# A change to a kernel

A Trainium2 kernel in raw Bass. Each change is traced through the code before it is run; then its result is given, and at the end why.

## The inputs

From the reference program:

~~~python
kernel_name = 'mk_sandwich_d1_jaxref_r8_140a74'
~~~

The reference program's inputs, by name, type and shape:

~~~text
L0_attn_x: float32 [2, 1024, 128]
L0_attn_wq: float32 [128, 1024]
L0_attn_wk_down: float32 [128, 64]
L0_attn_wv_down: float32 [128, 64]
L0_attn_wk_up: float32 [32, 128]
L0_attn_wv_up: float32 [32, 128]
L0_attn_wo: float32 [1024, 128]
L0_ffn_gate_weight: float32 [32, 128]
L0_ffn_gate_bias: float32 [32]
L0_ffn_w_gate: float32 [32, 128, 64]
L0_ffn_w_up: float32 [32, 128, 64]
L0_ffn_w_down: float32 [32, 64, 128]
L0_ffn_shared_w_gate: float32 [128, 64]
L0_ffn_shared_w_up: float32 [128, 64]
L0_ffn_shared_w_down: float32 [64, 128]
L0_ffn_anchor_w_gate: float32 [16, 128, 32]
L0_ffn_anchor_w_up: float32 [16, 128, 32]
L0_ffn_anchor_w_down: float32 [16, 32, 128]
~~~

## The kernel

This version passes the check below. Parts that the changes do not touch are left out, as marked.

~~~python
from contextlib import ExitStack
import concourse.bass as bass
from concourse import mybir
ACT = mybir.ActivationFunctionType
ALU = mybir.AluOpType
AX = mybir.AxisListType
F32 = mybir.dt.float32
F32R = mybir.dt.float32r
BF16 = mybir.dt.bfloat16
U32 = mybir.dt.uint32
P = 128
B, T, D = 2, 1024, 128
HEADS, GROUPS, HD, LAT = 8, 2, 128, 32
REP = HEADS // GROUPS
CH = 512
TPC = CH // P
CPB = T // CH
NCH = B * CPB
NT = B * T // P
SCALE = HD ** -0.5
EPS = 1e-5
QROWS = 3 * LAT
SHIFTS = 2
KROWS = QROWS + SHIFTS
MASK = -1e30
E, EI = 32, 64
L, LI = 16, 32
SI = 64
EG, ETOP, GTOP = 4, 6, 2
# ... lines 30 to 39 left out
CHUNKS = [(b, c if b == 0 else CPB - 1 - c) for b in range(B) for c in range(CPB)]
CHUNK = [CPB * b + c for b, c in CHUNKS]
# ... lines 42 to 45 left out
QRING = 3
HRING = 3
# ... lines 48 to 50 left out
ROUTED = {k: n for n, k in enumerate(k for k in range(NU) if k % MT != SHARED)}
# ... lines 52 to 55 left out
def pack(cols):
    return 4 if cols == P else 2 if cols == 2 * P else 1
# ... lines 58 to 64 stand in the diff
    return out
def p1_cols(ev):
    _, n, i, j, h, wide = ev
# ... lines 68 to 73 stand in the diff
PE_DEPTH = 17
DMA_TRIP = 200
class Order:
    def __init__(self):
        self.steps = {}
        self.bank = {}
        self.before = {}
    def step(self, engine, ev, cost, rank, *after, bank=0, until=None):
        assert ev not in self.steps, ev
        self.steps[ev] = (engine, cost, rank, [a for a in after if a], bank, until)
    def settle(self):
        steps = self.steps
        left = {ev: len(set(s[3])) for ev, s in steps.items()}
        next_of = {}
# ... lines 88 to 94 stand in the diff
        for ev in steps:
            if not left[ev]:
# ... lines 97 to 107 left out
        while any(ready.values()):
            best = None
            for engine, found in ready.items():
                options = []
                for ev in found:
                    _, _, rank, after, width, _ = steps[ev]
# ... lines 114 to 122 left out
            at, _, ev = best
            assert at < 1 << 60, ev
            engine, cost, _, _, width, _ = steps[ev]
# ... lines 126 to 141 left out
def plan():
    o = Order()
    step = o.step
    def chunk_of(n):
# ... lines 146 to 164 stand in the diff
        step("PE", ("kproj", c), 70, rank, ("xT_lo", c), ("wkv_split",), bank=1, until=("k_lo", c))
        step("ACT", ("k_hi", c), 60, rank, ("kproj", c), fed.get(c - 1) and ("k_dma", c - 1))
# ... lines 167 to 169 left out
        step("ACT", ("v_copy", c), 45, rank + 0.3, ("vproj", c))
        fed[c] = True
# ... lines 172 to 183 stand in the diff
            rank = n + 0.9 * x / len(steps) + 0.9
# ... lines 185 to 191 stand in the diff
        step("ACT", ("shift_copy", n), 60, n + 1, ("shift", n), n >= 2 and ("s_dma", n - 2))
        step("SP", ("s_dma", n), 60, n + 1, ("shift_copy", n))
        steps = p2_steps(n)
        for x, ev in enumerate(steps):
            _, _, kt, j, w = ev
# ... lines 197 to 203 stand in the diff
                on, okt = KT_AT[old]
                done = ("ones", on, okt) if okt % 2 == 0 else ("add", on, okt, 1)
# ... lines 206 to 218 left out
    for m in range(NCH):
        rank = GROUPS * m + 3.6
# ... lines 221 to 228 left out
        pace = PACE if m else 0
        step("DVE", ("post_mom2", m), 126, rank, ("post_add", m))
# ... lines 231 to 239 stand in the diff
                 r == 16 and prior and ("post_cwT", m - 1))
        step("PE", ("post_cwT", m), 45, rank + pace * ROUTE_STEPS, ("route", m, ROUTE_STEPS - 1), bank=1, until=("cwT_copy", m))
        step("ACT", ("cwT_copy", m), 45, rank + pace * ROUTE_STEPS, ("post_cwT", m), prior and ("cwb", 0, m - 1), prior and ("cwb", 1, m - 1))
        for part in range(2):
# ... lines 244 to 251 left out
    last_exp = ("exp", *p2_steps(NB - 1)[-1][1:])
    for k in range(NU):
        m, t = divmod(k, MT)
        rank = 100 + k
# ... lines 256 to 270 left out
        rank = 100 + MT * m + MT + 1
# ... lines 272 to 280 left out
KT = {at: k for k, at in enumerate(KT_AT)}
PLACED, PLAN = plan()
# ... lines 283 to 302 stand in the diff
H_LO = count("DVE", "lo")
RSTD = count("POOL", "xn_rstd", "post_rstd", "post_rstd2", "fin_rstd")
ADD = count("POOL", "add")
MUL = count("POOL", "mul")
WSPLIT = count("POOL", "wsplit")
LN = {ev: k for k, ev in enumerate(MOM)}
# ... lines 309 to 315 stand in the diff
            return ctx.enter_context(nc.sbuf_tensor(name, shape, dt))
        def sem(name):
            return ctx.enter_context(nc.semaphore(name))
        x_sb = sb("x_sb", [P, NT, D])
        xT_hi = sb("xT_hi", [P, NT * P], F32R)
        xT_lo = sb("xT_lo", [P, NT * P], F32R)
        kst = sb("kst", [P, GROUPS, B * T], F32R)
        qst = sb("qst", [P, QRING, REP, CH], F32R)
        v_sb = sb("v_sb", [P, NT, GROUPS * LAT])
        q_hi = sb("q_hi", [P, CH], F32R)
        q_lo = sb("q_lo", [P, CH], F32R)
        ylat = sb("ylat", [P, GROUPS, CH])
        w_hi = sb("w_hi", [P, 2, MT, P], F32R)
        w_lo = sb("w_lo", [P, 2, MT, P], F32R)
# ... lines 330 to 340 stand in the diff
        gwT_hi = sb("gwT_hi", [P, E], F32R)
        gwT_lo = sb("gwT_lo", [P, E], F32R)
        bias = sb("bias", [P, E])
        ident = sb("ident", [P, P])
# ... lines 345 to 349 left out
        cwb = sb("cwb", [P, 2, 2, CH])
        anchor_lo = sb("anchor_lo", [P, L])
        lower = sb("lower", [P, EG, EG])
        half = sb("half", [P, 1])
# ... lines 354 to 360 left out
        mv = sb("mv", [P, len(MOM), TPC, 2])
        var_eps = sb("var_eps", [P, len(MOM), TPC])
        neg_mean = sb("neg_mean", [P, len(MOM), TPC])
        rstd = sb("rstd", [P, len(MOM), TPC])
        offset = sb("offset", [P, len(MOM), TPC])
        normed_x = sb("normed_x", [P, TPC, D])
# ... lines 367 to 374 left out
        rank = sb("rank", [P, TPC, EG])
# ... lines 376 to 390 left out
        h_hi = sb("h_hi", [P, HRING, CH], F32R)
        h_lo = sb("h_lo", [P, HRING, CH], F32R)
        oT = sb("oT", [P, KTBUF * REP - 3 * HRING, CH])[:, 0, :]
# ... lines 394 to 399 stand in the diff
        total = ctx.enter_context(nc.psum_tensor("total", [P, CH], F32))
        def bank(ev):
            return ps[:, BANK[ev], :]
# ... lines 403 to 406 left out
        def rows_of(c):
            return x_sb[:, TPC * c:TPC * c + TPC, :]
# ... lines 409 to 416 stand in the diff
        gu_w_in = sem("gu_w_in")
        down_w_in = sem("down_w_in")
        k_in = [sem(f"k_in{c}") for c in range(NCH)]
        q_in = [sem(f"q_in{r}") for r in range(QRING)]
        shift_in = [sem(f"shift_in{r}") for r in range(QRING)]
        y_stored = sem("y_stored")
        filled = sem("filled")
# ... lines 424 to 426 left out
        mom_ready = sem("mom_ready")
# ... lines 428 to 434 stand in the diff
        copied = sem("copied")
        hi_ready = sem("hi_ready")
        lo_ready = sem("lo_ready")
# ... lines 438 to 458 left out
        x_rows = x.rearrange("b t d -> (b t) d").rearrange("(n p) d -> p n d", p=P)
# ... lines 460 to 462 left out
        def _(sp):
            def load_inner(experts, anchors, *shared):
                sp.dma_start(w_raw[:, 0:ET, :], experts.rearrange("p (t c) -> p t c", c=P)).then_inc(gu_w_in, 16)
                sp.dma_start(w_raw[:, ET:ET + LT, :], anchors.rearrange("p (t c) -> p t c", c=P)).then_inc(gu_w_in, 16)
                for r, part in enumerate(shared):
                    sp.dma_start(w_raw[:, SHARED, SI * r:SI * r + SI], part).then_inc(gu_w_in, 16)
# ... lines 469 to 476 stand in the diff
                        sp.wait_ge(misc_full, max(MISC["am",], MISC["am2",]))
                        load_inner(w_gate, anchor_w_gate, shared_w_up, shared_w_gate)
                    elif a == 1:
                        sp.wait_ge(split_done, len(WSPLITS))
# ... lines 481 to 510 left out
        def _(pool):
            links = [0]
            def link(ins):
                links[0] += 1
                ins.then_inc(pool_link, 1)
                pool.wait_ge(pool_link, links[0])
            link(nc.gpsimd.memset(ident[:], 0.0))
            nc.gpsimd.affine_select(out=ident[:], in_=ident[:], compare_op=ALU.not_equal, fill=1.0, base=0,
                                    pattern=[[-1, P]], channel_multiplier=1).then_inc(identity, 1)
# ... lines 520 to 526 stand in the diff
                    nc.gpsimd.tensor_scalar(neg_mean[:, k], mv[:, k, :, 0], -1.0, None, ALU.mult)
                    link(nc.gpsimd.tensor_scalar(var_eps[:, k], mv[:, k, :, 1], EPS, None, ALU.add))
                    link(nc.gpsimd.tensor_tensor(rstd[:, k], var_eps[:, k], half[:].to_broadcast([P, TPC]), ALU.pow))
                    nc.gpsimd.tensor_tensor(offset[:, k], neg_mean[:, k], rstd[:, k], ALU.mult).then_inc(rstd_ready, 1)
# ... lines 531 to 562 left out
                    pool.wait_ge(exp_ready, max(EXP["exp", *e[1:]] for e in p2_steps(n) if e[2] == kt and e[3] // 2 <= part))
# ... lines 564 to 572 left out
                elif kind == "wsplit":
                    _, a, t = ev
# ... lines 575 to 591 left out
                elif kind == "mul":
# ... lines 593 to 595 left out
                    if t == 0:
                        pool.wait_ge(copied, max(COPIED["cwb_copy", part, m] for part in range(2)))
                    nc.gpsimd.tensor_tensor(silu[:, k % HRING, :], silu[:, k % HRING, :], cwb[:, m % 2, t // ET, :], ALU.mult).then_inc(scaled_ready, 1)
        @block.scalar
        def _(act):
# ... lines 601 to 620 stand in the diff
                            act.wait_ge(misc_full, MISC["post_T", ev[1] - 1])
                    elif kind == "post_nrm2":
                        src = rows_of(CHUNK[ev[1]])
                    else:
                        src = tiles(bank(("fin_T", ev[1])))
# ... lines 626 to 631 left out
                    last.then_inc(normed_ready, 1)
                elif kind in ("xT_hi", "post_T_hi"):
                    c = ev[1] if kind == "xT_hi" else CHUNK[ev[1]]
# ... lines 635 to 653 stand in the diff
                    nc.scalar.activation(m_sb[:].rearrange("p g d -> p (g d)"), bank(("am2",))[:, 0:GROUPS * D], ACT.Copy).then_inc(copied, 1)
                elif kind == "v_copy":
                    c = ev[1]
                    act.wait_ge(misc_full, MISC["vproj", c])
# ... lines 658 to 665 left out
                elif kind == "exp":
                    _, n, kt, j, w = ev
                    k = KT[n, kt]
                    full = ("p2", *ev[1:])
                    cols = CH - first_col(n, kt)
# ... lines 671 to 710 left out
                elif kind == "hi":
                    k = ev[1]
                    rows = P if k in ROUTED else SI
# ... lines 714 to 724 left out
        def _(dve):
            links = [0]
            def link(ins):
                links[0] += 1
                ins.then_inc(vec_link, 1)
                dve.wait_ge(vec_link, links[0])
            def moments(ev, src):
# ... lines 732 to 737 left out
                last.then_inc(mom_ready, 1)
            def halves(dst_hi, dst_lo, src):
                link(nc.vector.tensor_copy(dst_hi, src))
# ... lines 741 to 763 stand in the diff
                    nc.vector.tensor_tensor(xT_lo[:, cols_of(c)], bank((kind[:-3], ev[1])), xT_hi[:, cols_of(c)].bitcast(F32), ALU.subtract).then_inc(lo_ready, 1)
                elif kind == "k_lo":
                    c = ev[1]
                    dve.wait_ge(hi_ready, HI["k_hi", c])
                    nc.vector.tensor_tensor(k_lo[:], bank(("kproj", c))[0:GROUPS * LAT], k_hi[:].bitcast(F32), ALU.subtract).then_inc(lo_ready, 1)
# ... lines 769 to 771 left out
                    nc.vector.tensor_tensor(q_lo[:], bank(("proj", n)), q_hi[:].bitcast(F32), ALU.subtract).then_inc(lo_ready, 1)
                elif kind == "max":
                    _, n, i, j, h, w = ev
# ... lines 775 to 805 left out
                    moments(ev, tiles(bank(("post_out", ev[1]))))
# ... lines 807 to 811 left out
                    moments(ev, tiles(bank(("fin_T", ev[1]))))
# ... lines 813 to 883 left out
                elif kind == "h":
                    k = ev[1]
                    rows = P if k in ROUTED else SI
# ... lines 887 to 893 left out
                elif kind == "lo":
                    k = ev[1]
                    rows = P if k in ROUTED else SI
# ... lines 897 to 899 left out
        def _(pe):
            def bank_turn(ev):
                for user in BEFORE[ev]:
                    kind = user[0]
                    if kind == "p1":
                        pe.wait_ge(max_ready, MAX["max", *user[1:]])
                    elif kind == "p2":
                        pe.wait_ge(exp_ready, EXP["exp", *user[1:]])
                    elif kind in ("xT", "post_T"):
                        pe.wait_ge(lo_ready, LO[kind + "_lo", user[1]])
                    elif kind == "kproj":
                        pe.wait_ge(lo_ready, LO["k_lo", user[1]])
# ... lines 912 to 918 stand in the diff
                        pe.wait_ge(copied, COPIED["v_copy", user[1]])
                    elif kind == "shift":
                        pe.wait_ge(copied, COPIED["shift_copy", user[1]])
                    elif kind == "post_logits":
                        pe.wait_ge(copied, COPIED["post_tanh", user[1]])
                    elif kind == "post_cwT":
                        pe.wait_ge(copied, COPIED["cwT_copy", user[1]])
                    elif kind == "cwb":
                        pe.wait_ge(copied, COPIED["cwb_copy", *user[1:]])
                    elif kind == "post_out":
                        pe.wait_ge(normed_ready, NORMED["post_nrm", user[1]])
                    elif kind == "fin_T":
                        pe.wait_ge(normed_ready, NORMED["fin_nrm", user[1]])
                    elif kind == "g":
                        pe.wait_ge(silu_ready, SILU["silu", user[1]])
                    else:
                        pe.wait_ge(h_lo_ready, H_LO["lo", user[1]])
            def three(dst, lhs, rhs):
                nc.tensor.matmul(dst, lhs[0], rhs[0], start=True, stop=False)
# ... lines 938 to 955 stand in the diff
                        g, j = h // REP, h % REP
                        last = nc.tensor.matmul(bank(ev)[LAT * j:LAT * j + LAT, D * g:D * g + D], smallT[:, E:E + LAT], wo_sb[:, h, :], start=True, stop=True)
                    last.then_inc(misc_full, 1)
# ... lines 959 to 964 stand in the diff
                    last.then_inc(misc_full, 1)
                elif kind == "kproj":
                    c = ev[1]
                    pe.wait_ge(wkv_ready, 1)
                    pe.wait_ge(lo_ready, LO["xT_lo", c])
                    bank_turn(ev)
                    three(bank(ev), (wkv_hi[:], wkv_lo[:]), (xT_hi[:, cols_of(c)], xT_lo[:, cols_of(c)])).then_inc(misc_full, 1)
                elif kind == "vproj":
# ... lines 973 to 977 left out
                    for t in range(TPC):
                        cols = slice(CH * c + P * t, CH * c + P * t + P)
                        last = three(bank(ev)[:, GROUPS * LAT * t:GROUPS * LAT * (t + 1)], (xT_hi[:, cols], xT_lo[:, cols]), (wkv_hi[:, wv], wkv_lo[:, wv]))
                    last.then_inc(misc_full, 1)
                elif kind == "proj":
                    n = ev[1]
# ... lines 984 to 999 stand in the diff
                    keys = p1_cols(ev)
# ... lines 1001 to 1007 left out
                elif kind == "shift":
# ... lines 1009 to 1013 left out
                    last.then_inc(misc_full, 1)
                elif kind == "p2":
                    _, n, kt, j, w = ev
                    b, c, g = BLOCKS[n]
# ... lines 1018 to 1023 stand in the diff
                    last = nc.tensor.matmul(s, kst[0:KROWS, g, at:at + P], qst[0:KROWS, n % QRING, j:j + w, CH - cols:CH], start=True, stop=not diag)
# ... lines 1025 to 1027 left out
                elif kind == "pv":
                    _, n, kt = ev
                    b, c, g = BLOCKS[n]
                    cols = slice(first_col(n, kt), CH)
                    pe.wait_ge(exp_ready, max(EXP["exp", *e[1:]] for e in p2_steps(n) if e[2] == kt))
# ... lines 1033 to 1040 left out
                elif kind == "ones":
                    _, n, kt = ev
                    cols = slice(first_col(n, kt), CH)
# ... lines 1044 to 1050 left out
                elif kind == "post_out":
# ... lines 1052 to 1057 left out
                            last = nc.tensor.matmul(bank(ev)[:, D * t:D * t + D], ylat[:, g, P * t:P * t + P], m_sb[:, g, :], start=(g == 0), stop=(g == GROUPS - 1))
                    last.then_inc(misc_full, 1)
# ... lines 1060 to 1065 stand in the diff
                        last = three(bank(ev)[:, E * t:E * t + E], (xT_hi[:, cols], xT_lo[:, cols]), (gwT_hi[:], gwT_lo[:]))
                    last.then_inc(misc_full, 1)
# ... lines 1068 to 1074 left out
                elif kind == "cwb":
                    _, part, m = ev
# ... lines 1077 to 1080 left out
                elif kind == "g":
                    k = ev[1]
                    m, t = divmod(k, MT)
                    cols = cols_of(CHUNK[m])
# ... lines 1085 to 1090 left out
                elif kind == "u":
                    k = ev[1]
                    m, t = divmod(k, MT)
                    cols = cols_of(CHUNK[m])
# ... lines 1095 to 1097 left out
                elif kind == "down":
                    k = ev[1]
                    m, t = divmod(k, MT)
                    rows = P if k in ROUTED else SI
# ... lines 1102 to 1110 left out
                elif kind == "fin_T":
                    m = ev[1]
                    pe.wait_ge(copied, COPIED["fin_copy", m])
                    bank_turn(ev)
# ... lines 1115 to 1123 stand in the diff
    from concourse.bass_utils import run_bass_kernel_spmd
    def inner(w, q):
# ... lines 1126 to 1130 left out
    laid = {
# ... lines 1132 to 1141 left out
        "ffn_w_down": lambda w: outer(w, EQ),
        "ffn_anchor_w_down": lambda w: outer(w, LQ),
# ... lines 1144 to 1152 stand in the diff
    build(nc, *args)
    r = run_bass_kernel_spmd(nc, [arrays], core_ids=[0])
    return r.results[0]["result"]
~~~

## The check

Each version is built for the chip and then run in the instruction-level simulator with its race detector on. The run must end, and the outputs must be finite and agree with the reference within bounds. A version can fail by a data race, a semaphore race, a deadlock, NaN or inf, wrong values, a read of memory that it has not written, or a refusal by the build. The simulator fills memory that was never written with NaN and refuses most reads of bytes that still belong to an earlier tile. The race detector takes semaphore waits and drains, with what follows from them, as order. Queue order serves between TensorE's matmuls and transposes, except in the row-tile case below; on another engine it does not order a compute instruction's write after an earlier compute instruction's read, whatever the distance. It also counts as data races, when nothing orders them, two engines on one PSUM bank and 32-partition quadrant, reads included; two matmuls from different row tiles of one tiling mode into one bank and quadrant; and two Pool instructions in which different Q7 cores both read or both write the same 16 partitions, the cores being counted from each operand's start partition. A wait on an engine's compute instruction covers its earlier compute instructions. Most reads of SBUF or PSUM bytes last written under another tensor's name are refused, padding included.

## Change 1, to the kernel above

~~~diff
--- before.py
+++ after.py
@@ -58,7 +58,7 @@
 def p1_steps(n):
     c = BLOCKS[n][1]
     out = []
-    for i in range(TPC):
+    for i in range(TPC) if n else reversed(range(TPC)):
         own = pack(P * (i + 1))
         out += [("p1", n, i, j, 0, 1) for j in range(REP) if c]
         out += [("p1", n, i, j, c, own) for j in range(0, REP, own)]
@@ -68,6 +68,7 @@
     return CH if h < BLOCKS[n][1] else P * (i + 1)
 def p2_steps(n):
     return [("p2", n, kt, j, w) for kt in range(kts(n)) for w in [pack(CH - first_col(n, kt))] for j in range(0, REP, w)]
+WARM = 14
 LATE = 82
 PACE = 0.5
 HOP = 10
@@ -88,7 +89,7 @@
         for ev, s in steps.items():
             for a in set(s[3]):
                 next_of.setdefault(a, []).append(ev)
-        end, lists = {}, {"PE": [], "DVE": [], "ACT": [], "POOL": [], "SP": []}
+        end, lists = {}, {"PE": [], "DVE": [], "ACT": [], "POOL": [], "SP": [], "landing": []}
         free = dict.fromkeys(lists, 0)
         ready = {e: [] for e in lists}
         users = [None] * BANKS
@@ -146,19 +147,50 @@
         b, c, _ = BLOCKS[n]
         return CPB * b + c
     step("SP", ("x_load",), 320, 0)
-    step("ACT", ("w_load",), 460, 0)
-    step("POOL", ("consts",), 220, 1.2, ("xn_rstd", 0))
-    step("DVE", ("wkv_split",), 70, 1.05, ("w_load",))
-    step("PE", ("am",), 250, 1.6, ("w_load",), bank=1, until=("a_split",))
-    step("PE", ("am2",), 150, 5, ("w_load",), bank=1, until=("m_copy",))
-    step("DVE", ("a_split",), 150, 1.5, ("am",))
-    step("ACT", ("m_copy",), 45, 5, ("am2",))
+    step("ACT", ("w_load",), 100, 0)
+    step("landing", ("small_in",), 300, 0)
+    step("landing", ("x_first",), 60, 0.1)
+    step("landing", ("wq_landed",), 200, 0.2)
+    step("landing", ("late_in",), 500, 0.3)
+    step("PE", ("warm",), 560, 0)
+    step("POOL", ("consts",), 220, 0)
+    step("DVE", ("unit_rows",), 180, 4.5, ("xT_lo", 1))
+    step("DVE", ("up_scale",), 15, 0.5, ("small_in",))
+    step("POOL", ("wk3",), 80, 0.5, ("small_in",))
+    step("DVE", ("wkv_split",), 55, 1.3, ("small_in",))
+    step("PE", ("am",), 180, 1.05, ("wq_landed",), ("up_scale",), bank=1, until=("a_lo",))
+    step("ACT", ("a3_hi",), 45, 1.05, ("am",))
+    step("DVE", ("a3_lo",), 45, 1.05, ("a3_hi",))
+    step("ACT", ("a_hi",), 38, 1.55, ("am",))
+    step("DVE", ("a_lo",), 45, 1.55, ("a_hi",), ("a3_lo",))
+    step("DVE", ("gw_split",), 40, 4, ("small_in",))
+    step("PE", ("am2",), 110, 1.78, ("late_in",), bank=1, until=("m_copy",))
+    step("ACT", ("m_copy",), 45, 1.78, ("am2",))
+    step("DVE", ("xn_mom", 0), 150, 1, ("x_first",))
+    step("POOL", ("xn_rstd", 0), 110, 0, ("xn_mom", 0))
+    step("DVE", ("xn_nrm0",), 75, 1, ("xn_rstd", 0))
+    step("ACT", ("xn_nrm", 0), 75, 1, ("xn_rstd", 0))
+    step("PE", ("xT", 0), 50, 1, ("xn_nrm", 0), ("xn_nrm0",), bank=1, until=("xT_lo", 0))
+    step("ACT", ("xT_hi", 0), 60, 1, ("xT", 0))
+    step("DVE", ("xT_lo", 0), 69, 1, ("xT_hi", 0))
+    step("PE", ("vproj", 0), 140, 2.3, ("xT_lo", 0), ("wkv_split",), bank=1, until=("v_copy", 0))
+    step("ACT", ("v_copy", 0), 45, 2.3, ("vproj", 0))
+    for g in range(GROUPS):
+        rank = 1.85 if g else 0.7
+        step("PE", ("k0", g), 70, rank, ("xT_lo", 0), ("wk3",), bank=1, until=("k0_lo", g))
+        step("ACT", ("k0_hi", g), 60, rank, ("k0", g))
+        step("DVE", ("k0_lo", g), 69, rank, ("k0_hi", g))
+    for j in range(REP):
+        rank = 0.75 + 0.02 * j
+        step("PE", ("q0", j), 70, rank, ("xT_lo", 0), ("a3_lo",), bank=1, until=("q0_lo", j))
+        step("ACT", ("q0_hi", j), 60, rank, ("q0", j))
+        step("DVE", ("q0_lo", j), 69, rank, ("q0_hi", j))
     fed = {}
-    for c in range(NCH):
-        rank = 1 if c == 0 else 2.2 if c == 1 else c + 1.5
-        step("DVE", ("xn_mom", c), 126, rank, ("x_load",), fed.get(c - 1) and ("xn_nrm", c - 1))
+    for c in range(1, NCH):
+        rank = 2.2 if c == 1 else c + 1.5
+        step("DVE", ("xn_mom", c), 126, rank, ("late_in",), ("xn_nrm", c - 1), ("xT_lo", 0) if c == 1 else ("q0_lo", REP - 1))
         step("POOL", ("xn_rstd", c), 170, rank, ("xn_mom", c))
-        step("ACT", ("xn_nrm", c), 165, rank, ("xn_rstd", c), fed.get(c - 1) and ("xT", c - 1))
+        step("ACT", ("xn_nrm", c), 165, rank, ("xn_rstd", c), ("xT", c - 1), c == 1 and ("q0_hi", REP - 1))
         step("PE", ("xT", c), 110, rank, ("xn_nrm", c), bank=1, until=("xT_lo", c))
         step("ACT", ("xT_hi", c), 60, rank, ("xT", c))
         step("DVE", ("xT_lo", c), 69, rank, ("xT_hi", c))
@@ -172,12 +204,13 @@
     for n in range(NB):
         b, c, g = BLOCKS[n]
         m = chunk_of(n)
-        rank = n + 0.2 if n else 1.7
-        step("PE", ("proj", n), 70, rank, ("xT_lo", m), ("a_split",), bank=1, until=("q_lo", n))
-        step("ACT", ("q_hi", n), 60, rank, ("proj", n), n >= 1 and ("q_dma", n - 1))
-        step("DVE", ("q_lo", n), 69, rank, ("q_hi", n), n >= 1 and ("q_dma", n - 1))
-        step("SP", ("q_dma", n), 180, rank, ("q_lo", n), n >= QRING and p2_steps(n - QRING)[-1])
-        ks = [("k_dma", CPB * b + cc) for cc in range(c + 1)]
+        rank = n + 0.2 if n > 1 else 1.8
+        if n:
+            step("PE", ("proj", n), 70, rank, ("xT_lo", m), ("a_lo",), bank=1, until=("q_lo", n))
+            step("ACT", ("q_hi", n), 60, rank, ("proj", n), n >= 2 and ("q_dma", n - 1))
+            step("DVE", ("q_lo", n), 69, rank, ("q_hi", n), n >= 2 and ("q_dma", n - 1))
+            step("SP", ("q_dma", n), 180, rank, ("q_lo", n), n >= QRING and p2_steps(n - QRING)[-1])
+        ks = [("k_dma", CPB * b + cc) if CPB * b + cc else ("k0_lo", g) for cc in range(c + 1)]
         vs = [("v_copy", CPB * b + cc) for cc in range(c + 1)]
         steps = p1_steps(n)
         for x, ev in enumerate(steps):
@@ -185,7 +218,8 @@
             _, _, i, j, h, wide = ev
             cols = p1_cols(ev)
             peak = ("max", *ev[1:])
-            step("PE", ev, wide * max(19, cols * 23 // CH) + 16 * (h == c), rank, ("q_dma", n), *ks, ("consts",), bank=1, until=peak)
+            qs = [("q_dma", n)] if n else [("q0_lo", jj) for jj in range(j, j + wide)]
+            step("PE", ev, wide * max(19, cols * 23 // CH) + 16 * (h == c), rank, *qs, *ks, ("consts",), bank=1, until=peak)
             step("DVE", peak, 15 + wide * cols * 104 // 1000, rank, ev, n >= 2 and ("nm_split", n - 2))
         step("DVE", ("nm_split", n), 45, n + 1, *[("max", *ev[1:]) for ev in steps], n >= 1 and ("shift", n - 1))
         step("PE", ("shift", n), 60, n + 1, ("nm_split", n), bank=1, until=("shift_copy", n))
@@ -197,7 +231,7 @@
             rank = n + 2 + x / len(steps)
             cols = CH - first_col(n, kt)
             diag = kt >= TPC * c
-            step("PE", ev, max(19, cols * w * 23 // CH) + 16 * diag, rank, ("s_dma", n), bank=1, until=("exp", *ev[1:]))
+            step("PE", ev, max(19, cols * w * 23 // CH) + 16 * diag, rank, ("s_dma", n), b and ("unit_rows",), bank=1, until=("exp", *ev[1:]))
             old = KT[n, kt] - KTBUF
             done = None
             if old >= 0:
@@ -231,9 +265,9 @@
         step("POOL", ("post_rstd2", m), 170, rank, ("post_mom2", m))
         step("ACT", ("post_nrm2", m), 165, rank, ("post_rstd2", m))
         step("PE", ("post_T", m), 110, rank, ("post_nrm2", m), bank=1, until=("post_T_lo", m))
-        step("ACT", ("post_T_hi", m), 60, rank, ("post_T", m), ("proj", GROUPS * m + 1), ("vproj", CHUNK[m]), ("kproj", CHUNK[m]))
+        step("ACT", ("post_T_hi", m), 60, rank, ("post_T", m), ("proj", GROUPS * m + 1), ("vproj", CHUNK[m]), ("kproj", CHUNK[m]) if CHUNK[m] else ("k0", GROUPS - 1))
         step("DVE", ("post_T_lo", m), 69, rank, ("post_T_hi", m))
-        step("PE", ("post_logits", m), 130, rank, ("post_T_lo", m), ("a_split",), bank=1, until=("post_tanh", m))
+        step("PE", ("post_logits", m), 130, rank, ("post_T_lo", m), ("gw_split",), bank=1, until=("post_tanh", m))
         step("ACT", ("post_tanh", m), 28, rank, ("post_logits", m), prior and ("route", m - 1, 0))
         for r in range(ROUTE_STEPS):
             step("DVE", ("route", m, r), ROUTE_COST[r], rank + pace * r, ("route", m, r - 1) if r else ("post_tanh", m), r == 0 and ("tables",),
@@ -283,20 +317,20 @@
 BANK, BEFORE = PLACED.bank, PLACED.before
 def count(engine, *kinds):
     return {ev: k + 1 for k, ev in enumerate(e for e in PLAN[engine] if e[0] in kinds)}
-MISC = count("PE", "xT", "kproj", "vproj", "proj", "am", "am2", "shift", "post_out", "post_T", "post_logits", "post_cwT", "cwb", "fin_T")
+MISC = count("PE", "xT", "k0", "q0", "kproj", "vproj", "proj", "am", "am2", "shift", "post_out", "post_T", "post_logits", "post_cwT", "cwb", "fin_T")
 SCORES = count("PE", "p1", "p2")
 PV = count("PE", "pv")
 ONES = count("PE", "ones")
 G = count("PE", "g")
 U = count("PE", "u")
 DOWN = count("PE", "down")
-HI = count("ACT", "xT_hi", "k_hi", "q_hi", "post_T_hi")
+HI = count("ACT", "xT_hi", "a3_hi", "a_hi", "k0_hi", "q0_hi", "k_hi", "q_hi", "post_T_hi")
 NORMED = count("ACT", "xn_nrm", "post_nrm", "post_nrm2", "fin_nrm")
 COPIED = count("ACT", "m_copy", "v_copy", "shift_copy", "cwT_copy", "cwb_copy", "post_tanh", "fin_copy")
 EXP = count("ACT", "exp")
 SILU = count("ACT", "silu")
 H_HI = count("ACT", "hi")
-LO = count("DVE", "xT_lo", "k_lo", "q_lo", "post_T_lo")
+LO = count("DVE", "xT_lo", "a3_lo", "a_lo", "k0_lo", "q0_lo", "k_lo", "q_lo", "post_T_lo")
 MAX = count("DVE", "max")
 MOM = count("DVE", "xn_mom", "post_mom", "post_mom2", "fin_mom")
 H = count("DVE", "h")
@@ -309,7 +343,9 @@
 MOM_OF = {"xn_rstd": "xn_mom", "post_rstd": "post_mom", "post_rstd2": "post_mom2", "fin_rstd": "fin_mom",
           "xn_nrm": "xn_mom", "post_nrm": "post_mom", "post_nrm2": "post_mom2", "fin_nrm": "fin_mom"}
 RSTD_OF = {"xn_nrm": "xn_rstd", "post_nrm": "post_rstd", "post_nrm2": "post_rstd2", "fin_nrm": "fin_rstd"}
-def build(nc, x, wq, wk_down, wv_down, wk_up, wv_up, wo, gate_weight, gate_bias, w_gate, w_up, w_down,
+def q_landed(n):
+    return 16 * 3 * (n // QRING + (n % QRING > 0))
+def build(nc, x, wq, small, wo, gate_bias, w_gate, w_up, w_down,
           shared_w_gate, shared_w_up, shared_w_down, anchor_w_gate, anchor_w_up, anchor_w_down, out):
     with ExitStack() as ctx:
         def sb(name, shape, dt=F32):
@@ -330,11 +366,9 @@
         with nc.sbuf_tensor("k_hi", [GROUPS * LAT, CH], F32R) as k_hi, nc.sbuf_tensor("k_lo", [GROUPS * LAT, CH], F32R) as k_lo:
             pass
         wd_hi = sb("wd_hi", [P, MT, D], F32R)
-        wkv = sb("wkv", [P, P])
+        small_w = sb("small_w", [P, P + 3 * E])
         wkv_hi = sb("wkv_hi", [P, P], F32R)
         wkv_lo = sb("wkv_lo", [P, P], F32R)
-        smallT = sb("smallT", [P, 3 * E])
-        a_s = sb("a_s", [P, HEADS * LAT])
         a_hi = sb("a_hi", [P, HEADS * LAT], F32R)
         a_lo = sb("a_lo", [P, HEADS * LAT], F32R)
         m_sb = sb("m_sb", [P, GROUPS, D])
@@ -394,6 +428,9 @@
         wd_lo = sb("wd_lo", [P, MT, P], F32R)
         wqT = raw[:, 0:HEADS * HD].rearrange("p (h d) -> p h d", d=D)
         wo_sb = raw[:, HEADS * HD:2 * HEADS * HD].rearrange("p (h d) -> p h d", d=D)
+        wkv, smallT = small_w[:, 0:P], small_w[:, P:]
+        a3_hi, a3_lo = (part[:, 0, 0:REP * QROWS] for part in (h_hi, h_lo))
+        wk3_hi, wk3_lo = (part[:, 1, 0:GROUPS * QROWS] for part in (h_hi, h_lo))
         w_raw = raw[:, 0:MT * P].rearrange("p (t c) -> p t c", c=P)
         ps = ctx.enter_context(nc.psum_tensor("ps", [P, BANKS, CH], F32))
         acc = ctx.enter_context(nc.psum_tensor("acc", [P, CH], F32))
@@ -409,8 +446,7 @@
         def cols_of(c):
             return slice(CH * c, CH * c + CH)
         x_in = [sem(f"x_in{c}") for c in range(NCH)]
-        kv_w_in = sem("kv_w_in")
-        up_w_in = sem("up_w_in")
+        small_in = sem("small_in")
         wq_in = sem("wq_in")
         wo_in = sem("wo_in")
         bias_in = sem("bias_in")
@@ -428,7 +464,13 @@
         rstd_ready = sem("rstd_ready")
         normed_ready = sem("normed_ready")
         wkv_ready = sem("wkv_ready")
-        a_ready = sem("a_ready")
+        gw_ready = sem("gw_ready")
+        var0_ready = sem("var0_ready")
+        rstd0_ready = sem("rstd0_ready")
+        up_scaled = sem("up_scaled")
+        wk3_ready = sem("wk3_ready")
+        normed0_ready = sem("normed0_ready")
+        unit_rows = sem("unit_rows")
         resid_ready = sem("resid_ready")
         y_ready = sem("y_ready")
         misc_full = sem("misc_full")
@@ -469,8 +511,11 @@
             for ev in PLAN["SP"]:
                 kind = ev[0]
                 if kind == "x_load":
-                    for c in range(NCH):
+                    sp.dma_start(rows_of(0), x_rows[:, 0:TPC, :]).then_inc(x_in[0], 16)
+                    sp.dma_start(wo_sb, wo.rearrange("p (h d) -> p h d", d=D)).then_inc(wo_in, 16)
+                    for c in range(1, NCH):
                         sp.dma_start(rows_of(c), x_rows[:, TPC * c:TPC * c + TPC, :]).then_inc(x_in[c], 16)
+                    sp.dma_start(bias[:], gate_bias.partition_broadcast(P)).then_inc(bias_in, 16)
                 elif kind == "load":
                     a = ev[1]
                     if a == 0:
@@ -520,7 +565,21 @@
             pool.wait_ge(filled, 2)
             for ev in PLAN["POOL"]:
                 kind = ev[0]
-                if kind in ("xn_rstd", "post_rstd", "post_rstd2", "fin_rstd"):
+                if ev == ("xn_rstd", 0):
+                    k = LN["xn_mom", 0]
+                    pool.wait_ge(var0_ready, 1)
+                    nc.gpsimd.tensor_tensor(rstd[:, k], var_eps[:, k], half[:].to_broadcast([P, TPC]), ALU.pow).then_inc(rstd_ready, 1)
+                elif kind == "wk3":
+                    pool.wait_ge(small_in, 16)
+                    wk = wkv[:, 0:GROUPS * LAT].rearrange("p (l g) -> p g l", g=GROUPS)
+                    for g in range(GROUPS):
+                        rows = slice(QROWS * g, QROWS * g + QROWS)
+                        src = wk[:, g, :].unsqueeze(1).to_broadcast([P, 3, LAT])
+                        link(nc.gpsimd.tensor_copy(wk3_hi[:, rows].rearrange("p (r l) -> p r l", l=LAT), src))
+                        last = nc.gpsimd.tensor_tensor(wk3_lo[:, rows].rearrange("p (r l) -> p r l", l=LAT), src,
+                                                       wk3_hi[:, rows].bitcast(F32).rearrange("p (r l) -> p r l", l=LAT), ALU.subtract)
+                    last.then_inc(wk3_ready, 1)
+                elif kind in ("xn_rstd", "post_rstd", "post_rstd2", "fin_rstd"):
                     mom = (MOM_OF[kind], ev[1])
                     k = LN[mom]
                     pool.wait_ge(mom_ready, MOM[mom])
@@ -601,20 +660,37 @@
             for ev in PLAN["ACT"]:
                 kind = ev[0]
                 if kind == "w_load":
+                    act.dma_start(small_w[:], small).then_inc(small_in, 16)
                     act.dma_start(wqT, wq.rearrange("p (h d) -> p h d", d=D)).then_inc(wq_in, 16)
-                    act.dma_start(wkv[:, 0:GROUPS * LAT], wk_down).then_inc(kv_w_in, 16)
-                    act.dma_start(wkv[:, GROUPS * LAT:], wv_down).then_inc(kv_w_in, 16)
-                    for r, part in enumerate((wk_up, wv_up, gate_weight)):
-                        act.dma_start(smallT[:, E * r:E * r + E], part).then_inc(up_w_in, 16)
-                    act.dma_start(wo_sb, wo.rearrange("p (h d) -> p h d", d=D)).then_inc(wo_in, 16)
-                    act.dma_start(bias[:], gate_bias.partition_broadcast(P)).then_inc(bias_in, 16)
+                elif kind == "a3_hi":
+                    act.wait_ge(misc_full, MISC["am",])
+                    for r in range(3):
+                        last = nc.scalar.activation(a3_hi.rearrange("p (j r l) -> p r j l", l=LAT, r=3)[:, r],
+                                                    bank(("am",))[:, 0:REP * LAT].rearrange("p (l j) -> p j l", j=REP), ACT.Copy)
+                    last.then_inc(hi_ready, 1)
+                elif kind == "a_hi":
+                    act.wait_ge(misc_full, MISC["am",])
+                    nc.scalar.activation(a_hi[:], bank(("am",))[:, 0:HEADS * LAT], ACT.Copy).then_inc(hi_ready, 1)
+                elif kind == "k0_hi":
+                    g = ev[1]
+                    act.wait_ge(misc_full, MISC["k0", g])
+                    nc.scalar.activation(kst[0:QROWS, g, cols_of(0)], bank(("k0", g))[0:QROWS], ACT.Copy).then_inc(hi_ready, 1)
+                elif kind == "q0_hi":
+                    j = ev[1]
+                    act.wait_ge(misc_full, MISC["q0", j])
+                    nc.scalar.activation(qst[0:QROWS, 0, j, :], bank(("q0", j))[0:QROWS], ACT.Copy).then_inc(hi_ready, 1)
+                elif ev == ("xn_nrm", 0):
+                    k = LN["xn_mom", 0]
+                    act.wait_ge(rstd0_ready, 1)
+                    for t in range(TPC - 1, TPC):
+                        last = nc.scalar.activation(normed_x[:, t, :], x_sb[:, t, :], ACT.Identity, bias=offset[:, k, t:t + 1], scale=rstd[:, k, t:t + 1])
+                    last.then_inc(normed_ready, 1)
                 elif kind in ("xn_nrm", "post_nrm", "post_nrm2", "fin_nrm"):
                     k = LN[MOM_OF[kind], ev[1]]
                     act.wait_ge(rstd_ready, RSTD[RSTD_OF[kind], ev[1]])
                     if kind == "xn_nrm":
                         src = rows_of(ev[1])
-                        if ev[1] >= 1:
-                            act.wait_ge(misc_full, MISC["xT", ev[1] - 1])
+                        act.wait_ge(misc_full, MISC["xT", ev[1] - 1])
                     elif kind == "post_nrm":
                         src = tiles(bank(("post_out", ev[1])))
                         if ev[1] >= 1:
@@ -635,19 +711,19 @@
                     full = (kind[:-3], ev[1])
                     act.wait_ge(misc_full, MISC[full])
                     if kind == "post_T_hi":
-                        act.wait_ge(misc_full, max(MISC["proj", GROUPS * ev[1] + 1], MISC["vproj", c], MISC["kproj", c]))
+                        act.wait_ge(misc_full, max(MISC["proj", GROUPS * ev[1] + 1], MISC["vproj", c], MISC["kproj", c] if c else MISC["k0", GROUPS - 1]))
                     nc.scalar.activation(xT_hi[:, cols_of(c)], bank(full), ACT.Copy).then_inc(hi_ready, 1)
                 elif kind == "k_hi":
                     c = ev[1]
                     act.wait_ge(misc_full, MISC["kproj", c])
-                    if c >= 1:
+                    if c >= 2:
                         act.wait_ge(k_in[c - 1], 16 * 3)
                     nc.scalar.activation(k_hi[:], bank(("kproj", c))[0:GROUPS * LAT], ACT.Copy).then_inc(hi_ready, 1)
                 elif kind == "q_hi":
                     n = ev[1]
                     act.wait_ge(misc_full, MISC["proj", n])
-                    if n >= 1:
-                        act.wait_ge(q_in[(n - 1) % QRING], 16 * 3 * ((n - 1) // QRING + 1))
+                    if n >= 2:
+                        act.wait_ge(q_in[(n - 1) % QRING], q_landed(n - 1))
                     nc.scalar.activation(q_hi[:], bank(("proj", n)), ACT.Copy).then_inc(hi_ready, 1)
                 elif kind == "m_copy":
                     act.wait_ge(misc_full, MISC["am2",])
@@ -741,23 +817,53 @@
                 return nc.vector.tensor_tensor(dst_lo, src, dst_hi.bitcast(F32), ALU.subtract)
             nc.vector.memset(half[:], -0.5).then_inc(filled, 1)
             nc.vector.memset(ones[:], 1.0).then_inc(filled, 1)
-            nc.vector.memset(kst[QROWS:KROWS, :, :].bitcast(F32), 1.0).then_inc(filled, 1)
+            nc.vector.memset(kst[QROWS:KROWS, :, 0:T].bitcast(F32), 1.0).then_inc(unit_rows, 1)
             for ev in PLAN["DVE"]:
                 kind = ev[0]
                 if kind == "xn_mom":
                     c = ev[1]
                     dve.wait_ge(x_in[c], 16)
                     moments(ev, rows_of(c))
+                    if c == 0:
+                        dve.wait_ge(mom_ready, MOM[ev])
+                        nc.vector.tensor_scalar(var_eps[:, LN[ev]], mv[:, LN[ev], :, 1], EPS, None, ALU.add).then_inc(var0_ready, 1)
+                elif kind == "unit_rows":
+                    nc.vector.memset(kst[QROWS:KROWS, :, T:].bitcast(F32), 1.0).then_inc(unit_rows, 1)
                 elif kind == "wkv_split":
-                    dve.wait_ge(kv_w_in, 32)
-                    halves(wkv_hi[:], wkv_lo[:], wkv[:]).then_inc(wkv_ready, 1)
-                elif kind == "a_split":
-                    dve.wait_ge(up_w_in, 16 * 3)
-                    halves(gwT_hi[:], gwT_lo[:], smallT[:, 2 * E:3 * E])
-                    dve.wait_ge(misc_full, MISC["am",])
-                    link(nc.vector.tensor_scalar(a_s[:].rearrange("p (g l j) -> p g j l", l=LAT, j=REP),
-                                                 bank(("am",))[:, 0:HEADS * LAT].rearrange("p (g j l) -> p g j l", l=LAT, j=REP), SCALE, None, ALU.mult))
-                    halves(a_hi[:], a_lo[:], a_s[:]).then_inc(a_ready, 1)
+                    dve.wait_ge(small_in, 16)
+                    halves(wkv_hi[:], wkv_lo[:], wkv).then_inc(wkv_ready, 1)
+                elif kind == "gw_split":
+                    dve.wait_ge(small_in, 16)
+                    halves(gwT_hi[:], gwT_lo[:], smallT[:, 2 * E:3 * E]).then_inc(gw_ready, 1)
+                elif kind == "up_scale":
+                    dve.wait_ge(small_in, 16)
+                    nc.vector.tensor_scalar(smallT[:, 0:LAT], smallT[:, 0:LAT], SCALE, None, ALU.mult).then_inc(up_scaled, 1)
+                elif kind == "xn_nrm0":
+                    k = LN["xn_mom", 0]
+                    dve.wait_ge(rstd_ready, RSTD["xn_rstd", 0])
+                    nc.vector.scalar_tensor_tensor(offset[:, k], mv[:, k, :, 0], -1.0, rstd[:, k], ALU.mult, ALU.mult).then_inc(rstd0_ready, 1)
+                    dve.wait_ge(rstd0_ready, 1)
+                    for t in range(TPC - 1):
+                        last = nc.vector.tensor_scalar(normed_x[:, t, :], x_sb[:, t, :], rstd[:, k, t:t + 1], offset[:, k, t:t + 1], ALU.mult, ALU.add)
+                    last.then_inc(normed0_ready, 1)
+                elif kind == "a_lo":
+                    dve.wait_ge(hi_ready, HI["a_hi",])
+                    nc.vector.tensor_tensor(a_lo[:], bank(("am",))[:, 0:HEADS * LAT], a_hi[:].bitcast(F32), ALU.subtract).then_inc(lo_ready, 1)
+                elif kind == "a3_lo":
+                    dve.wait_ge(hi_ready, HI["a3_hi",])
+                    nc.vector.tensor_tensor(a3_lo.rearrange("p (j r l) -> p j r l", l=LAT, r=3),
+                                            bank(("am",))[:, 0:REP * LAT].rearrange("p (l j) -> p j l", j=REP).unsqueeze(2).to_broadcast([P, REP, 3, LAT]),
+                                            a3_hi.bitcast(F32).rearrange("p (j r l) -> p j r l", l=LAT, r=3), ALU.subtract).then_inc(lo_ready, 1)
+                elif kind == "k0_lo":
+                    g = ev[1]
+                    mid = kst[LAT:2 * LAT, g, cols_of(0)]
+                    dve.wait_ge(hi_ready, HI["k0_hi", g])
+                    nc.vector.tensor_tensor(mid, bank(("k0", g))[LAT:2 * LAT], mid.bitcast(F32), ALU.subtract).then_inc(lo_ready, 1)
+                elif kind == "q0_lo":
+                    j = ev[1]
+                    end = qst[2 * LAT:QROWS, 0, j, :]
+                    dve.wait_ge(hi_ready, HI["q0_hi", j])
+                    nc.vector.tensor_tensor(end, bank(("q0", j))[2 * LAT:QROWS], end.bitcast(F32), ALU.subtract).then_inc(lo_ready, 1)
                 elif kind in ("xT_lo", "post_T_lo"):
                     c = ev[1] if kind == "xT_lo" else CHUNK[ev[1]]
                     dve.wait_ge(hi_ready, HI[kind[:-2] + "hi", ev[1]])
@@ -912,7 +1018,9 @@
                     elif kind == "proj":
                         pe.wait_ge(lo_ready, LO["q_lo", user[1]])
                     elif kind == "am":
-                        pe.wait_ge(a_ready, 1)
+                        pe.wait_ge(lo_ready, LO["a_lo",])
+                    elif kind in ("k0", "q0"):
+                        pe.wait_ge(lo_ready, LO[kind + "_lo", user[1]])
                     elif kind == "am2":
                         pe.wait_ge(copied, COPIED["m_copy",])
                     elif kind == "vproj":
@@ -938,18 +1046,34 @@
                 nc.tensor.matmul(dst, lhs[0], rhs[1], start=False, stop=False)
                 return nc.tensor.matmul(dst, lhs[1], rhs[0], start=False, stop=True)
             pe.wait_ge(identity, 1)
-            pe.wait_ge(filled, 3)
+            pe.wait_ge(filled, 2)
             for ev in PLAN["PE"]:
                 kind = ev[0]
-                if kind == "am":
-                    pe.wait_ge(up_w_in, 16 * 3)
+                if kind == "warm":
+                    for _ in range(WARM):
+                        nc.tensor.matmul(total[:, 0:P], ident[:], ident[:], start=True, stop=True)
+                elif kind == "k0":
+                    g = ev[1]
+                    pe.wait_ge(wk3_ready, 1)
+                    pe.wait_ge(lo_ready, LO["xT_lo", 0])
+                    bank_turn(ev)
+                    own = slice(QROWS * g, QROWS * g + QROWS)
+                    three(bank(ev)[0:QROWS], (wk3_hi[:, own], wk3_lo[:, own]), (xT_hi[:, cols_of(0)], xT_lo[:, cols_of(0)])).then_inc(misc_full, 1)
+                elif kind == "q0":
+                    j = ev[1]
+                    pe.wait_ge(lo_ready, max(LO["a3_lo",], LO["xT_lo", 0]))
+                    bank_turn(ev)
+                    own = slice(QROWS * j, QROWS * j + QROWS)
+                    three(bank(ev)[0:QROWS], (a3_hi[:, own], a3_lo[:, own]), (xT_hi[:, cols_of(0)], xT_lo[:, cols_of(0)])).then_inc(misc_full, 1)
+                elif kind == "am":
+                    pe.wait_ge(up_scaled, 1)
                     pe.wait_ge(wq_in, 16)
                     bank_turn(ev)
                     for h in range(HEADS):
-                        last = nc.tensor.matmul(bank(ev)[:, LAT * h:LAT * h + LAT], wqT[:, h, :], smallT[:, 0:LAT], start=True, stop=True)
+                        last = nc.tensor.matmul(bank(ev)[:, 0:HEADS * LAT].rearrange("p (g l j) -> p g j l", l=LAT, j=REP)[:, h // REP, h % REP, :], wqT[:, h, :], smallT[:, 0:LAT], start=True, stop=True)
                     last.then_inc(misc_full, 1)
                 elif kind == "am2":
-                    pe.wait_ge(up_w_in, 16 * 3)
+                    pe.wait_ge(small_in, 16)
                     pe.wait_ge(wo_in, 16)
                     bank_turn(ev)
                     for h in range(HEADS):
@@ -959,6 +1083,8 @@
                 elif kind in ("xT", "post_T"):
                     nrm = ("xn_nrm" if kind == "xT" else "post_nrm2", ev[1])
                     pe.wait_ge(normed_ready, NORMED[nrm])
+                    if ev == ("xT", 0):
+                        pe.wait_ge(normed0_ready, 1)
                     bank_turn(ev)
                     for t in range(TPC):
                         last = nc.tensor.transpose(bank(ev)[:, P * t:P * t + P], normed_of(nrm)[:, t, :], ident[:])
@@ -984,16 +1110,21 @@
                     b, c, g = BLOCKS[n]
                     m = CPB * b + c
                     heads = slice(REP * LAT * g, REP * LAT * (g + 1))
-                    pe.wait_ge(a_ready, 1)
-                    pe.wait_ge(lo_ready, LO["xT_lo", m])
+                    pe.wait_ge(lo_ready, max(LO["a_lo",], LO["xT_lo", m]))
                     bank_turn(ev)
                     three(bank(ev), (a_hi[:, heads], a_lo[:, heads]), (xT_hi[:, cols_of(m)], xT_lo[:, cols_of(m)])).then_inc(misc_full, 1)
                 elif kind == "p1":
                     _, n, i, j, h, w = ev
                     b, c, g = BLOCKS[n]
-                    pe.wait_ge(q_in[n % QRING], 16 * 3 * (n // QRING + 1))
-                    for cc in range(c + 1):
-                        pe.wait_ge(k_in[CPB * b + cc], 16 * 3)
+                    if n:
+                        pe.wait_ge(q_in[n % QRING], q_landed(n))
+                    else:
+                        pe.wait_ge(lo_ready, max(LO["q0_lo", jj] for jj in range(j, j + w)))
+                    for kc in range(CPB * b, CPB * b + c + 1):
+                        if kc:
+                            pe.wait_ge(k_in[kc], 16 * 3)
+                        else:
+                            pe.wait_ge(lo_ready, LO["k0_lo", g])
                     pe.wait_ge(masks, 3)
                     bank_turn(ev)
                     at = T * b + CH * h
@@ -1018,6 +1149,7 @@
                     diag = kt >= TPC * c
                     cols = CH - first_col(n, kt)
                     pe.wait_ge(shift_in[n % QRING], 16 * (n // QRING + 1))
+                    pe.wait_ge(unit_rows, b + 1)
                     bank_turn(ev)
                     at = T * b + P * kt
                     s = bank(ev)[:, 0:w * cols].rearrange("p (w c) -> p w c", w=w)
@@ -1060,6 +1192,7 @@
                 elif kind == "post_logits":
                     m = ev[1]
                     pe.wait_ge(lo_ready, LO["post_T_lo", m])
+                    pe.wait_ge(gw_ready, 1)
                     bank_turn(ev)
                     for t in range(TPC):
                         cols = slice(CH * CHUNK[m] + P * t, CH * CHUNK[m] + P * t + P)
@@ -1115,9 +1248,10 @@
                     for t in range(TPC):
                         last = nc.tensor.transpose(bank(ev)[:, P * t:P * t + P], oT[:, P * t:P * t + P], ident[:])
                     last.then_inc(misc_full, 1)
-_NAMES = ["attn_x", "attn_wq", "attn_wk_down", "attn_wv_down", "attn_wk_up", "attn_wv_up", "attn_wo", "ffn_gate_weight", "ffn_gate_bias",
+_NAMES = ["attn_x", "attn_wq", "small", "attn_wo", "ffn_gate_bias",
           "ffn_w_gate", "ffn_w_up", "ffn_w_down", "ffn_shared_w_gate", "ffn_shared_w_up", "ffn_shared_w_down", "ffn_anchor_w_gate",
           "ffn_anchor_w_up", "ffn_anchor_w_down"]
+_SMALL = ["attn_wk_down", "attn_wv_down", "attn_wk_up", "attn_wv_up", "ffn_gate_weight"]
 def kernel(**inputs):
     import numpy as np
     import concourse.bacc as bacc
@@ -1144,9 +1278,11 @@
     }
     nc = bacc.Bacc("TRN2", target_bir_lowering=False, num_devices=1)
     arrays, args = {}, []
+    given = {name[3:]: np.asarray(a) for name, a in inputs.items()}
+    given = {name: laid[name](a) if name in laid else a for name, a in given.items()}
+    given["small"] = np.concatenate([given[name] for name in _SMALL], axis=1)
     for name in _NAMES:
-        a = np.asarray(inputs[f"L0_{name}"])
-        a = np.ascontiguousarray(laid[name](a) if name in laid else a)
+        a = np.ascontiguousarray(given[name])
         arrays[f"in_{name}"] = a
         args.append(nc.dram_tensor(f"in_{name}", a.shape, mybir.dt.from_np(a.dtype), kind="ExternalInput").ap())
     args.append(nc.dram_tensor("result", (B, T, D), F32, kind="ExternalOutput").ap())
~~~

### Trace

1. The hunks, in order.
- `p1_steps`: block 0 visits `i` = 3, 2, 1, 0. `WARM = 14` and a "landing" list are added.
- `plan`: new steps `warm`, `unit_rows`, `up_scale`, `wk3`, `a3_hi/lo`, `a_hi/lo`, `gw_split`, `xn_nrm0`, `k0*`, `q0*`. The chunk loop starts at 1. `proj`, `q_hi`, `q_lo` and `q_dma` are skipped for n = 0.
- `MISC`, `HI`, `LO` count the new kinds. `q_landed` is new.
- Buffers: `small_w` [128, 224] replaces `wkv` and `smallT`; `a_s` goes. `a3_*` and `wk3_*` are views of `h_hi`/`h_lo`, slots 0 and 1.
- Semaphores: `small_in`, `gw_ready`, `var0_ready`, `rstd0_ready`, `up_scaled`, `wk3_ready`, `normed0_ready`, `unit_rows` are added; `a_ready`, `kv_w_in`, `up_w_in` go.
- SP loads `wo` and `bias`. Pool gains `xn_rstd` 0 and `wk3`. ACT and DVE gain the hi/lo steps. The `kst` memset is cut in two.
- PE gains `warm`, `k0`, `q0`; `am` writes through a rearranged view. The host concatenates `small`.

2. `small_w`. Width is 128 + 3·32 = 224. `wkv` is columns 0:128, `smallT` 128:224: wk_up 128:160, wv_up 160:192, gate 192:224, matching the order of `_SMALL`. `up_scale` rewrites 128:160 in place; `wkv_split` reads 0:128, `wk3` 0:64, `gw_split` 192:224, `am2` 160:192. All are disjoint from the rewrite. The one reader of 128:160 is `am`, held by `pe.wait_ge(up_scaled, 1)`. One DMA feeds `small_in`, so 16 is the full count.

3. Layout of `am`. The output is `bank[:, 0:256].rearrange("p (g l j) -> p g j l")[:, h // REP, h % REP, :]`: head h lands at column 128·g + 4·l + j, a step of 4. Head 0 writes 0, 4, …, 124; head 5 writes 129, 133, …; head 7 ends at 255. Each matmul has `start=True, stop=True`. The Trainium skill, "PSUM — Partial Sum Buffer", states that the first-matmul flag clears the written bits and leaves the data, so earlier heads keep their columns. `a_hi` copies 0:256 in the (g l j) order that `a_s` had. `a3_hi` reads 0:128 as `p (l j) -> p j l`, group 0, into (j r l), 4·96 = 384 ≤ 512 columns. This assumes block 0 has g = 0; `BLOCKS` is left out.

4. Four readers of the `am` bank. `a3_hi` and `a_hi` (ACT) and `a3_lo` and `a_lo` (DVE) each read that bank on all 128 partitions. The plan gives: `a3_hi` after `am`; `a3_lo` after `a3_hi`; `a_hi` after `am` only; `a_lo` after `a_hi` and `a3_lo`. The waits in the code:
- `a3_hi`: `act.wait_ge(misc_full, MISC["am",])`.
- `a_hi`: `act.wait_ge(misc_full, MISC["am",])`, nothing else.
- `a3_lo`: `dve.wait_ge(hi_ready, HI["a3_hi",])`.
- `a_lo`: `dve.wait_ge(hi_ready, HI["a_hi",])`.
`a3_hi` against `a3_lo` and `a_hi` against `a_lo` are ordered directly. `a3_hi` has rank 1.05 and `a_hi` 1.55 with the same predecessor, so the plan should place `a3_hi` first; a wait on `a_hi` then covers `a3_hi`, which closes `a3_hi` against `a_lo`.

5. Is `a_hi` (ACT) ordered against `a3_lo` (DVE)? Forward: `a3_lo` waits for the `hi_ready` count of `a3_hi`, which lies below that of `a_hi`, so it does not wait for `a_hi`. Backward: `a_hi` has no wait on `lo_ready`. Only an ACT wait placed between `a3_hi` and `a_hi` that follows from `a3_lo` could order them. Candidates:
- `xn_nrm` 0 waits `rstd0_ready`, raised in `xn_nrm0`; this helps only if `a3_lo` stands before `xn_nrm0` on DVE.
- `xT_hi` 0 waits `MISC["xT", 0]`, which follows `normed0_ready`, the same condition.
- `q0_hi` waits `MISC["q0", j]`, and `q0` waits `LO["a3_lo",]`; this helps if a `q0_hi` stands before `a_hi`.

6. Plan times, taken from the costs; the body of `settle` is left out, so these are estimates. Landing: `small_in` ends near 300, `x_first` 360, `wq_landed` 560. PE: `warm` 0–560, `am` about 570–750. DVE: `xn_mom` 0 370–520, Pool `xn_rstd` 0 to about 640, `xn_nrm0` and `xn_nrm` 0 about 650–725. So `xn_nrm0` precedes `a3_lo`, and the first two candidates give no order. After `am`: PE `xT` 0 750–800; ACT `a3_hi` 760–805; then ACT takes `a_hi` at 805 or `xT_hi` 0 at about 810–870. `xT_lo` 0 ends near 950, `k0` 0 and `q0` 0 follow, so `q0_hi` 0 cannot be ready before about 1100. `a_hi` has been ready since 760 and ACT is idle from 870 at the latest; a choice by start time `at` places it there, before any `k0_hi` or `q0_hi`. `a3_lo` falls at about 815–860. The pair is then two engines reading one bank and quadrant with no semaphore path between them. The same skill page states that a ScalarE read and a VectorE read of one bank and quadrant collide, and the check counts reads.

7. Chunk 0 normalisation. `var_eps` is written after `dve.wait_ge(mom_ready, MOM[ev])`; Pool reads it after `var0_ready` and `half` after `filled` 2; `offset` is written after `rstd_ready`; ACT and DVE read it after `rstd0_ready`. DVE writes tiles 0–2 of `normed_x`, ACT tile 3; `xT` 0 waits both `normed_ready` and `normed0_ready`. `filled` now shows two printed increments and PE waits 2, consistent.

8. `wk3`. The copy writes `wk3_hi` columns 0:96 for g = 0 and 96:192 for g = 1, with `link` before the subtract that reads them. Operands start at partition 0 throughout. `last.then_inc(wk3_ready, 1)` sits on the g = 1 subtract and covers the earlier ones. Output dtype is float32r from a Pool copy; the Trainium skill does not say whether the build accepts it.

9. `k0` and `q0`. `k0_hi` writes `kst[0:96, g, 0:512]`; `k0_lo` waits `HI["k0_hi", g]` and rewrites rows 32:64 as bank minus hi. `q0_lo` rewrites rows 64:96. K stack hi, lo, hi against Q stack hi, hi, lo gives three products. Each lo reads PSUM once and SBUF once at the same start partition. The bank is released by `LO[kind + "_lo", …]`.

10. `q_landed`: n = 1, 2 → 48; n = 3 → 48 (slot 0, first DMA); n = 4, 5 → 96; n = 6 → 96; n = 7 → 144. These match DMAs of 3·16 with block 0 omitted. `unit_rows`: batch 0 waits 1, batch 1 waits 2; both increments come from DVE memsets. `post_T_hi` for chunk 0 waits `MISC["k0", 1]`; `q0` has lower rank on PE than `proj` 1. `warm` writes `total` after `identity`, with later writes on the same engine; the readers of `total` are left out.

11. Weighing. The counts, layouts and chunk 0 waits close. The open fault is step 5–6: `a_hi` on ACT and `a3_lo` on DVE read the `am` bank with no wait between them, and the estimated plan puts no covering wait in the gap. It comes early, before any attention step, and the detector judges by waits rather than timing. A refusal of the strided matmul output or the float32r Pool copy would come first but has no printed support. The forecast is a PSUM bank conflict reported as a data race.

Verdict before the run: it fails with a data race (chance of passing: 14 in 100).

### Result

The version failed with a data race.

~~~text
PsumBankConflict: PSUM bank conflict (core 0): DVE READ(ps) and the earlier Activation READ(ps) both use PSUM bank 0, partitions 0-31, and nothing orders them: the earlier instruction is Activation instruction #7 and engine DVE is only synchronized with Activation instructions through #6.
Prior Instruction I-711 : ACT Activation wait:S[misc_full]>=1 out=[dt.float32r@a_hi_set:[[256, 128], [1, 256]]] in=[dt.float32@ps_set:[[3072, 128], [1, 256]], 0, 1, 0] func=ActivationFunctionType.Copy  update:S[hi_ready]++1
Current Instruction I-2062 : DVE TensorTensor wait:S[hi_ready]>=1 out=[dt.float32r@h_lo_set:[[1536, 128], [1, 384]]] in=[dt.float32@ps_set:[[3072, 128], [1, 4], [0, 3], [4, 32]], dt.float32@h_hi_set:[[1536, 128], [1, 384]]] op=AluOpType.subtract  update:S[lo_ready]++1
~~~

## Trying a fix

Steps 5 and 6 found this. In the message, DVE `a3_lo` (I-2062) waits `hi_ready` for 1 and reaches Activation #6, while `a_hi` (I-711) is #7 on PSUM bank 0. The repair must put `a_hi` after `a3_lo`, in plan and wait.

~~~diff
--- before.py
+++ after.py
@@ -162,5 +162,5 @@
     step("ACT", ("a3_hi",), 45, 1.05, ("am",))
     step("DVE", ("a3_lo",), 45, 1.05, ("a3_hi",))
-    step("ACT", ("a_hi",), 38, 1.55, ("am",))
+    step("ACT", ("a_hi",), 38, 1.55, ("am",), ("a3_lo",))
     step("DVE", ("a_lo",), 45, 1.55, ("a_hi",), ("a3_lo",))
     step("DVE", ("gw_split",), 40, 4, ("small_in",))
@@ -670,4 +670,5 @@
                     last.then_inc(hi_ready, 1)
                 elif kind == "a_hi":
+                    act.wait_ge(lo_ready, LO["a3_lo",])
                     act.wait_ge(misc_full, MISC["am",])
                     nc.scalar.activation(a_hi[:], bank(("am",))[:, 0:HEADS * LAT], ACT.Copy).then_inc(hi_ready, 1)
~~~

The four reads of the `am` bank now form one chain: `a3_hi`, `a3_lo`, `a_hi`, `a_lo`. The plan holds the same edge, so the new ACT wait cannot close a cycle, and no count changes. Later steps and banks may be placed differently. The main risk is a second fault that this early stop hid, in the left-out `k_dma` or `q_dma` code or in the reused `h_hi` and `h_lo` slots. Chance of passing: 77 in 100.

The patched version passed the check.

The run confirms that the bank conflict is gone, and the check found no second fault behind it; the patched version was not run on a chip. The totals of the counts are unchanged, as the text above says, but the value that a wait uses may shift where the plan places steps differently. The patch cures the fault. It gives up any overlap of `a_hi` with `a3_lo`. The kept `misc_full` wait of `a_hi` is now implied. The order could also be mended at `a3_lo`, by planning it after `a_hi` and waiting for `HI["a_hi",]`. The plan edge and the wait were not tested apart.

## Why change 1 failed

The deciding rule is that two engines on one bank and 32-partition quadrant need an order, even when both only read. The check counts such reads, and the Trainium skill, "PSUM — Partial Sum Buffer", states the rule for the chip.

Before the change, the VectorE step `a_split` alone read the `am` result, so no pair of readers existed.

A chip would be harmed if the reads overlap: that page gives status 1004 and mostly wrong read data (not run on a chip).

The trace in hindsight. Step 5 decided it: the waits that it reads for `a3_lo` and `a_hi` leave the pair unordered. Its claim that only an ACT wait between `a3_hi` and `a_hi` could order them is too narrow. A DVE wait before `a3_lo` that covers `a_hi` would also do, such as the wait of `xT_lo` 0 on `xT_hi` 0 if the plan put `a_hi` before `xT_hi` 0 and `xT_lo` 0 before `a3_lo`. The message rules this out, since DVE is synchronized only through #6.

Step 6 rested on estimated times, since most of `settle` is left out. The message bears out the order they gave, though it shows no times: `misc_full>=1` puts `am` before `xT` 0, and #7 after #6 likely puts `a_hi` straight after `a3_hi`. Step 3 assumed g = 0 for block 0 with `BLOCKS` left out. Step 10 inferred the order of `q0` from rank and could not see the readers of `total`.

The patched version keeps the strided `am` output and the float32r Pool copy and passes, so the build accepts both.

To carry over. When a change splits the evacuation of one PSUM bank into several ScalarE and VectorE reads, list every cross-engine pair of readers that share a 32-partition quadrant and find the wait that orders each. A shared wait on the producing matmul does not order the readers against each other.
